# A change to a kernel

A Trainium2 kernel in raw Bass. Each change is traced through the code before it is run; then its result is given, and at the end why.

## The inputs

The reference program's inputs, by name, type and shape:

~~~text
x: float32 [625, 1024]
src: int32 [10625]
dst: int32 [10625]
edge_type_8: int32 [10625]
edge_weight: float32 [10625]
L0_gnn_W: float32 [1024, 1024]
L0_mix_Wq: float32 [1024, 1024]
L0_mix_Wk: float32 [1024, 1024]
L0_mix_Wv: float32 [1024, 1024]
L0_mix_proj: float32 [1024, 256]
L0_ffn_router_w: float32 [1024, 16]
L0_ffn_router_b: float32 [16]
L0_ffn_w_gate: float32 [16, 1024, 1408]
L0_ffn_w_up: float32 [16, 1024, 1408]
L0_ffn_w_down: float32 [16, 1408, 1024]
L0_ffn_sw_gate: float32 [1024, 1408]
L0_ffn_sw_up: float32 [1024, 1408]
L0_ffn_sw_down: float32 [1408, 1024]
L1_gnn_weight: float32 [8, 1024, 1024]
L1_gnn_root: float32 [1024, 1024]
L1_gnn_bias: float32 [1024]
L1_gnn_w_gate: float32 [2048, 1024]
L1_gnn_b_gate: float32 [1024]
L1_mix_Wqkv: float32 [1024, 3072]
L1_mix_bqkv: float32 [3072]
L1_mix_Wout: float32 [1024, 1024]
L1_mix_bout: float32 [1024]
L1_mix_omega: float32 [64, 256]
L1_ffn_w_router: float32 [1024, 8]
L1_ffn_w1: float32 [8, 1024, 64]
L1_ffn_w3: float32 [8, 1024, 64]
L1_ffn_w2: float32 [8, 64, 1024]
L1_ffn_ws1: float32 [1024, 64]
L1_ffn_ws3: float32 [1024, 64]
L1_ffn_ws2: float32 [64, 1024]
~~~

## The kernel

This version passes the check below. Parts that the changes do not touch are left out, as marked.

~~~python
import concourse.bass as bass
from concourse import mybir
ALU = mybir.AluOpType
ACT = mybir.ActivationFunctionType
F32 = mybir.dt.float32
F32R = mybir.dt.float32r
BF16 = mybir.dt.bfloat16
I32 = mybir.dt.int32
U32 = mybir.dt.uint32
U16 = mybir.dt.uint16
I16 = mybir.dt.int16
AX = mybir.AxisListType.X
N, D, T, TP = 625, 1024, 5, 125
NT, H = 628, 314
KD = D // 128
EC = 85
# ... lines 17 to 33 left out
        self.name, self.sem, self.step, self.n, self.at = name, nc.alloc_semaphore(name), step, 0, {}
    def up(self, *keys):
        self.n += self.step
        for k in keys:
            self.at[k] = self.n
        return self.sem, self.step
# ... lines 40 to 50 left out
    def wait_ge(self, sig, *key):
        v = sig.n if not key else sig.at.get(key[0], 0) if self.counting else sig.at[key[0]]
        if v > self.had.get(sig.name, 0):
            self.e.wait_ge(sig.sem, v)
            self.had[sig.name] = v
class Banks:
# ... lines 57 to 65 left out
        for key, got in self.group.items():
# ... lines 67 to 71 left out
    def take(self, key, n=1, wide=1):
        got, at = [], self.next
# ... lines 74 to 84 left out
        for i, b in enumerate(got):
# ... lines 86 to 89 left out
    def before(self, key, i=None):
        return self.need[key][i] if i is not None else [x for y in self.need[key] for x in y]
    def out(self, key, i=0, tag=None):
        self.outs.setdefault((key, i), []).append(tag)
        return self.emptied[self.group[key][i]].sem, 1
    def done(self, key, i=0, tag=None):
        return self.emptied[self.group[key][i]], (key, i, tag)
    def empty(self, key, i=0):
# ... lines 98 to 104 left out
def shares(k):
    return [(0, 112), (112, TP)] if k == TP else [(0, k)]
class Chunk:
    def __init__(self, key, src, n, region, keep=None, pool=False, raw=None, part=0, with_it=()):
        self.key, self.src, self.n, self.region, self.keep, self.pool, self.raw = key, src, n, region, keep, pool, raw
        self.part, self.with_it = part, with_it
class Weights:
    def __init__(self, m):
        self.m, self.all, self.of = m, [], {}
    def add(self, key, src, n, region, **how):
        self.of[key] = len(self.all)
        self.all.append(Chunk(key, src, n, region, **how))
    def add_two(self, keys, src, n, region):
        self.add(keys[0], src, n, region, with_it=keys[1:])
        self.add(keys[1], src, n, region, part=1)
    def place_loads(self, raws, highs):
        mine = [c for c in self.all if c.region == 1]
        last_in, held, load = {}, {}, -1
        for i, c in enumerate(mine):
            if not c.part:
                load += 1
                c.raw = raws[load % len(raws)]
                c.raw_over = last_in.get(c.raw)
            else:
                c.raw = raws[load % len(raws)]
            last_in[c.raw] = c
            c.slot = highs[i % len(highs)]
            c.over, held[c.slot] = held.get(c.slot), c
            at = slice(c.part * c.n, (c.part + 1) * c.n)
            c.at, c.lo, c.hi = self.m[c.raw][:, at], self.m[c.raw + "_l"][:, at], self.m[c.slot][:, 0:c.n]
        self.last_in = last_in | held
    def place(self, raws, rings):
        self.place_loads(raws[1], rings[1])
        for r in (0, 2, 3):
            mine = [c for c in self.all if c.region == r]
            was, held, slot, i = {}, {}, 0, 0
            for c in mine:
                if c.raw is None:
# ... lines 143 to 149 stand in the diff
                c.slot = rings[r][slot % len(rings[r])]
                slot += 1
                c.over, held[c.slot] = held.get(c.slot), c
                c.hi, c.lo = self.m[c.slot + "_h"][:, 0:c.n], self.m[c.slot + "_l"][:, 0:c.n]
        self.rings = rings
    def due(self, key, done, ahead=None):
        i = self.of[key]
        r = self.all[i].region
        end = min(i + (ahead or len(self.rings[r])), len(self.all))
        while self.all[end - 1].region != r:
# ... lines 160 to 165 left out
    def at(self, name, off, n, dt=F32):
        assert off % 32 == 0 and off + n * (2 if dt in (BF16, U16, I16) else 4) <= self.size, (name, off, n)
        return self.nc.alloc_sbuf_tensor_at(name, [128, n], dt, offset=self.base + off)[:, :]
def mm(e, out, l, r, start, stop):
    return e.matmul(out, l, r, start=start, stop=stop, skip_group_check=True)
def mm3(e, outs, L, Rs, start, stop):
    k = len(outs)
    for part, (l, rp) in enumerate(((L[0], 0), (L[0], 1), (L[1], 0))):
        for i in range(k):
            ins = mm(e, outs[i], l, Rs[i][rp], start and part == 0, stop and part == 2)
# ... lines 176 to 196 left out
class Program:
    def __init__(self, nc, a, out):
# ... lines 199 to 206 left out
        self.ei = nc.dram_tensor("scr_ei", (E0 * C0 + 2 * N, D), F32).ap()
# ... lines 208 to 217 left out
        self.ident, self.iota = m["cst"][:, 0:128], m["cst"][:, 128:128 + NT]
# ... lines 219 to 221 left out
    def memory(self, nc):
# ... lines 223 to 232 left out
        def at(name, off, n, dt=F32):
            m[name] = M.at(name, off, n, dt)
# ... lines 235 to 237 left out
        R1, R2, R3, U, W = self.oR1, self.oR2, self.oR3, self.oU, self.oW
        pair("nat", R1, 5120)
        pair("uT", R1, 5024)
        pair("T", R2, 5024)
        at("x", self.oX, 5120)
        for i in range(2):
# ... lines 244 to 251 stand in the diff
        for i, o in enumerate((U + 14144, R3 + 26816, W + 22528)):
            at(f"hs{i}", o, F0, F32R)
        for i in range(5):
# ... lines 255 to 257 left out
        pair("proj", U, 2048)
# ... lines 259 to 273 left out
        for i in range(4):
            for j, n in enumerate(("lh", "ll")):
                at(f"{n}{i}", U + 12640 + (2 * i + j) * 512, 128, F32R)
        at("wsoh", R2, T * EC, BF16)
        at("wssc", R2 + 864, T * EC, BF16)
        at("wst", R2 + 2592, T * EC)
        at("soh", U, T * EC, BF16)
        at("ssc", U + 864, T * EC, BF16)
        at("st1", U + 2592, T * EC)
        at("y", R1, T * D)
        for i, n in enumerate(("s1", "s2")):
            pair(n, R1 + 20480 + i * 8000, 4 * S2)
            at(n, R1 + 20480 + i * 8000 + 4000, 4 * S2)
        pair("s5", R1 + 36480, 4 * TP)
        at("s5", R1 + 38496, 4 * TP)
        for i, n in enumerate(("s3", "s4")):
# ... lines 290 to 309 left out
        at("inv", R1 + 40512, T * 8)
        at("wrow", R3 + 36864, NW * 8)
        rows_at = [R3 + 20480, R3 + 24576] + [R3 + 28672, R3 + 32768] + [R1 + i * 4096 for i in range(4)]
# ... lines 313 to 392 left out
        at("widx", B + 3040, EC, I32)
        at("idx", B + 3392, EC, I32)
        at("dat2", B + 3744, EC * 4)
        S1 = o[0]
        for n in ("srcf", "dstf", "typf", "w", "bk", "blk"):
            small(n, EC)
        small("dat", EC * 4)
        small("gblk", NG)
        small("goff", NG, I32)
        at("ei", R2 + 27776, 3 * EC, I32)
# ... lines 403 to 409 left out
        small("bcol", 7 * 8)
# ... lines 411 to 417 left out
        for i, (n, dt) in enumerate((("gidx", I32), ("gtl", F32), ("gw", F32))):
# ... lines 419 to 422 left out
        small("cb", T * 16, BF16)
# ... lines 424 to 433 left out
    def s(self, name):
        if name not in self.sigs:
            self.sigs[name] = Sig(self.nc, name)
        return self.sigs[name]
    def landed(self, name):
        name = "landed_" + RAWS.get(name, name)
        if name not in self.sigs:
            self.sigs[name] = Sig(self.nc, name, 16)
        return self.sigs[name]
    def weights(self):
        a, m = self.a, self.m
        W = self.W = Weights(m)
        def kept(name, i, n):
            return tuple(m[name + j][:, i * n:(i + 1) * n] for j in ("_h", "_l"))
# ... lines 448 to 456 stand in the diff
            for i in range(4):
                W.add(("W0", h, i), a["W0"][h, i], 1024, 0)
        for k in range(KD):
            W.add(("WvT", k), a["WvT"][k * 128:(k + 1) * 128, :], 1024, 0)
        W.add(("om", 0), a["om"], 512, 0, keep=kept("om", 0, 512))
        W.add(("rw", 0), a["rw"], 1024, 0)
        def unit(i, region):
            kind, f0, z = self.units[i]
            if kind == "gate":
                W.add(("swg", z), a["swg"][z], 1024, region)
            elif kind == "up":
                W.add(("swu", z), a["swu"][z], 1024, region)
            else:
                for i in range(0, self.width[f0], 2):
                    n = min(2, self.width[f0] - i)
                    W.add(("swd", f0, z, i // 2), a["swd"][z][:, (f0 + i) * 512:(f0 + i + n) * 512], n * 512, region)
# ... lines 473 to 506 left out
        for h in range(2):
            for part in (1, 0):
                for i in range(4):
                    if (h, part, i) == (1, 0, 3):
                        W.add(("zgate", h, part, i), a["gate"][part, h, i], 1024, 3, keep=(m["zgp_h"], m["zgp_l"]))
                    else:
                        W.add(("zgate", h, part, i), a["gate"][part, h, i], 1024, 3)
# ... lines 514 to 524 left out
        raw, rawe = [f"wr{i}" for i in range(3)], [f"pr{i}" for i in range(5)]
# ... lines 526 to 559 left out
    def scalar(self, e):
# ... lines 561 to 568 left out
        self.a_high(q, ("rel", 0, 0, 0))
# ... lines 570 to 598 left out
        self.p_keep(q)
        self.p_relations(q)
        self.p_rows(q)
        self.p_gate(q)
# ... lines 603 to 623 stand in the diff
                self.s_store_rows(q, 8, (0, 1, 4, 2, 3))
            if c.key == ("qkv", 1):
                self.s_values(q, 0)
            if c.key[0] == "qkv" and c.key[1] > 9:
# ... lines 628 to 632 left out
            if c.part:
                continue
            if c.raw_over and c.region == 1:
                q.wait_ge(self.s("product"), c.raw_over.key)
            elif c.raw_over:
                q.wait_ge(*self.low(c.raw_over.key))
            elif c.region == 1 and c.raw in ("pr0", "pr1", "pr2"):
                q.wait_ge(self.s("aggregated"), T - 1)
            elif c.region == 1:
                q.wait_ge(self.s("product"), self.last0)
                q.wait_ge(*self.low(self.last0))
            elif c.region == 2:
                for n in {"wr0": ("pr4",), "wr1": ("pr4", "hs2"), "wr2": ("hs2",)}[c.raw]:
                    q.wait_ge(self.s("product"), self.W.last_in[n].key)
            elif c.region == 3:
# ... lines 648 to 654 stand in the diff
        for i, j in shares(TP):
            e.dma_start(ov[i:j, :, 0:512], rows(self.x, T)[i:j, :, 0:512]).then_inc(*self.landed("out0").up(0))
        for t in range(T):
            q.wait_ge(*self.ps.done(("w2", 1), t))
            for i, j in shares(TP):
# ... lines 660 to 665 left out
    def a_high(self, q, key, ahead=None):
        for c in self.W.due(key, self.split, ahead):
            q.wait_ge(self.landed(c.raw), c.key)
            self.a_place(q, c)
            q.e.activation(c.hi, c.at, ACT.Copy).then_inc(*self.s("high").up(c.key))
            self.split += 1
    def a_place(self, q, c):
        if c.over:
            q.wait_ge(self.s("product"), c.over.key)
        elif c.key in (("rw1", 0), ("zgate", 1, 0, 3)):
            q.wait_ge(self.s("x_with"), ("bg", T - 1))
        elif c.key == ("w1", 0):
            q.wait_ge(self.s("summed"), (NW - 1, 1))
        elif c.region == 3:
            q.wait_ge(self.s("product"), ("block", 8, {"ws0": 4, "ws1": 12}[c.slot]))
        elif c.region == 1:
# ... lines 682 to 684 left out
        elif c.region == 2 and c.slot:
            for n in ("pr3",) if c.slot == "ws0" else ("pr3", "pr4"):
                q.wait_ge(self.s("product"), self.W.last_in[n].key)
    def v_low(self, q, key, ahead=None):
        for c in self.W.due(key, self.split, ahead):
            if not c.pool:
                q.wait_ge(self.s("high"), c.key)
                lo, at, hi = c.lo, c.at, c.hi
                if c.key[0] in ("rw", "rw1"):
                    lo, at, hi = (z.rearrange("p (k c) -> p k c", c=128)[:, :, i:i + 16] for z, i in ((c.hi, 16), (c.at, 16), (c.hi, 0)))
                lo_of(q.e, lo, at, hi).then_inc(*self.s("low").up(c.key))
            self.split += 1
# ... lines 697 to 730 left out
    def t_trn(self, q, key, name="T"):
# ... lines 732 to 749 left out
    def t_nat(self, q, name, h, nk, lhs, ready=None, more=(), slot=None, last=None):
# ... lines 751 to 756 left out
        for i in range((nk + 1) // 2):
# ... lines 758 to 763 left out
            for at, (j, t) in enumerate(steps):
# ... lines 765 to 774 left out
                elif at == len(steps) - 1:
# ... lines 776 to 779 left out
    def v_add_x1(self, q, group, h, t):
        c = slice(t * D + h * 512, t * D + (h + 1) * 512)
        q.wait_ge(self.s("product"), (*group, "t", t))
        q.wait_ge(*self.xd)
        tt(q.e, self.x[:, c], self.ps.one(self.ps.group[group][t], TP), self.x[:, c], ALU.add).then_inc(*self.ps.out(group, t))
    def v_add_x(self, q, group, h):
        for t in range(T):
            self.v_add_x1(q, group, h, t)
        self.xd = self.ps.done(group, T - 1)
    def v_stats(self, q, L, t, c):
        o = self.m["st"][0:TP, t * 12 + c * 6:t * 12 + c * 6 + 6]
        i = self.m["x"][0:TP, t * D + c * 512:t * D + (c + 1) * 512]
        q.e.bn_stats(o, i).then_inc(*self.s("stats").up((L, t, c)))
        self.stats_at = (L, t, c)
    def v_aggregate(self, q, t):
        q.wait_ge(self.s("stats"), self.stats_at)
        q.e.bn_aggr(self.m["mv"][0:TP, 2 * t:2 * t + 2], self.m["st"][0:TP, t * 12:(t + 1) * 12]).then_inc(*self.s("deviation").up())
# ... lines 797 to 803 stand in the diff
                self.t_turn_norm(q, 0, t)
            self.t_feature(q, "Wk", o)
        for t in range(2, T):
            self.t_turn_norm(q, 0, t)
        self.ps.held = set()
    def t_feature(self, q, n, o):
        e, m, ps = q.e, self.m, self.ps
        bs = ps.group[n]
        if o == 0:
            for emptied in ps.before(n):
                q.wait_ge(*emptied)
            q.wait_ge(*self.low(("proj", 0)))
        hi, lo = self.t_chunk(q, (n, o))
        for k in range(KD):
            if o == 0 and k == KD // 2:
                q.wait_ge(*self.low(("proj", 1)))
# ... lines 820 to 823 left out
    def t_count(self, q, name, nb, scan):
        e, m, ps = q.e, self.m, self.ps
        tot = scan[0:TP, EC - 1:nb * EC:EC]
# ... lines 827 to 829 left out
        q.wait_ge(self.s("sorted"), (name, "scan"))
        q.wait_ge(self.s("sorted"), "trib")
        mm(e, ps.one(b, TP, 0, nb), m["trib"][0:TP, 0:TP], tot, True, True)
        mm(e, ps.one(b, TP, 64, nb), m["oneb"][0:TP, 0:TP], tot, True, True).then_inc(*self.s("sort_sums").up(name))
    def a_keep(self, q, n, name, pieces=range(4)):
        for i in pieces:
            q.wait_ge(self.s("product"), (n, 2 * i + 1 if n == "Wk" else KD - 1))
# ... lines 837 to 843 left out
    first_chunks = (("proj", 0), ("Wk", 0), ("proj", 1))
    def a_features(self, q):
        for key in self.first_chunks:
            c = self.W.all[self.W.of[key]]
            q.e.dma_start(c.at, c.src).then_inc(*self.landed(c.raw).up(c.key))
        q.wait_ge(self.s("row_of_zeros"), 0)
        q.e.activation(self.m["r1"][0:1, :], self.m["zrow"][0:1, 0:T], ACT.Sqrt).then_inc(*self.s("root").up("table"))
        for i in range(2):
            self.a_high(q, ("proj", i))
        for o in range(KD - 3):
            self.a_high(q, ("Wk", o))
        self.a_high(q, ("Wk", KD - 3))
        self.a_deviation(q, 0)
        self.a_normalize(q, 0, 0)
        self.a_high(q, ("Wk", KD - 2))
        for t in range(1, 3):
            self.a_normalize(q, 0, t)
        self.a_turned_norm(q, 0, 0)
        for t in range(3, T):
            self.a_normalize(q, 0, t)
        self.a_turned_norm(q, 0, 1)
        self.a_keep(q, "Wk", "g", range(2))
        self.a_turned_norm(q, 0, 2)
        self.a_keep(q, "Wk", "g", range(2, 4))
        for t in range(3, T):
            self.a_turned_norm(q, 0, t)
        for t in range(T):
            self.a_norm(q, 0, t)
    def v_features(self, q):
        e, m, S = q.e, self.m, self.s("sorted")
        srcf, dstf, typf, w_, bk, blk = (m[n][0:TP, :] for n in ("srcf", "dstf", "typf", "w", "bk", "blk"))
        e.memset(m["none"], -1.0).then_inc(*S.up("none"))
# ... lines 876 to 887 stand in the diff
        ts(e, blk, srcf, float(TP), None, ALU.is_ge).then_inc(*S.up())
        for j in range(2, T):
            q.wait_ge(S)
# ... lines 891 to 895 left out
        q.wait_ge(self.landed("edge_weight"), 0)
        e.tensor_copy(dat[:, :, 2], w_)
        e.tensor_copy(dat[:, :, 3], typf).then_inc(*S.up("dat"))
        q.wait_ge(self.landed("cst"), 0)
        self.v_buckets(q, T, blk, "wsoh")
# ... lines 901 to 921 stand in the diff
    def v_buckets(self, q, nb, bucket, soh):
        q.wait_ge(self.s("sorted"))
        tt(q.e, self.m[soh][0:TP, :].rearrange("p (b c) -> p b c", b=nb), self.iota[0:TP, 0:nb].unsqueeze(2).to_broadcast([TP, nb, EC]),
           bucket.unsqueeze(1).to_broadcast([TP, nb, EC]), ALU.is_equal).then_inc(*self.s("sorted").up())
    def v_rank(self, q, name, a, b, soh, ssc):
        c = slice(a * EC, b * EC)
        q.wait_ge(self.s("sorted"))
        q.e.tensor_tensor_scan(self.m[ssc][0:TP, c], self.m["oneb"][0:TP, 0:1].to_broadcast([TP, (b - a) * EC]), self.m[soh][0:TP, c],
                               0.0, ALU.mult, ALU.add).then_inc(*self.s("sorted").up((name, "scan")))
    def v_ends(self, q, name, nb, size, scan):
        e, m, ps, S = q.e, self.m, self.ps, self.s("sorted")
# ... lines 933 to 935 left out
        before, total = ps.one(b, TP, 0, nb), ps.one(b, TP, 64, nb)
        own = m[scan][0:TP, EC - 1:nb * EC:EC]
# ... lines 938 to 963 left out
    def v_groups(self, q, end, at, off, unit, key):
        e, S = q.e, self.s("sorted")
        iota = self.iota[0:at.shape[0], 0:NG]
        end = end[0:at.shape[0], :]
# ... lines 968 to 974 left out
    def v_placed(self, q, name, a, b, base):
        e, m, S = q.e, self.m, self.s("sorted")
        soh, ssc, st = {"weighted": ("wsoh", "wssc", "wst"), "related": ("soh", "ssc", "st1")}[name]
        of = lambda n: m[n][0:TP, a * EC:b * EC].rearrange("p (b c) -> p b c", b=b - a)
        st = m[st][0:TP, 0:(b - a) * EC].rearrange("p (b c) -> p b c", b=b - a)
        q.wait_ge(S)
        tt(e, st, of(ssc), base[:, a:b].unsqueeze(2).to_broadcast([TP, b - a, EC]), ALU.add).then_inc(*S.up())
        q.wait_ge(S)
        tt(e, st, st, of(soh), ALU.mult).then_inc(*S.up())
    def v_positions(self, q, name, nb, pos):
        st = self.m[{"weighted": "wst", "related": "st1"}[name]][0:TP, 0:nb * EC]
        q.wait_ge(self.s("sorted"))
        q.e.tensor_reduce(pos, st.rearrange("p (b c) -> p c b", b=nb), AX, ALU.add).then_inc(*self.s("sorted").up())
    def v_index(self, q, pos, tmp, nch, idx, key):
        e, S = q.e, self.s("sorted")
# ... lines 990 to 1000 left out
    def v_sort(self, q, step):
        e, m, S = q.e, self.m, self.s("sorted")
        srcf, dstf, typf, bk, blk = (m[n][0:TP, :] for n in ("srcf", "dstf", "typf", "bk", "blk"))
        dat = m["dat2"][0:TP, :].rearrange("p (c f) -> p c f", f=4)
        if step == 0:
            q.wait_ge(self.s("mix0_sums"), ("qf", 1))
            q.wait_ge(self.s("sorted"))
# ... lines 1008 to 1029 left out
    def p_sort(self, q):
        e, m = q.e, self.m
        q.wait_ge(self.s("sorted"), "none")
        wedges = self.d_wedges.rearrange("(p c) f -> p (c f)", p=128)
        e.dma_start(wedges, m["none"][:, 0:NW * 4]).then_inc(*self.landed("no_edges").up(0))
        self.p_low(q, ("proj", 1))
        self.p_low(q, ("Wk", 1))
        q.wait_ge(self.s("sorted"), "widx")
        q.wait_ge(self.s("sorted"), "dat")
        q.wait_ge(self.landed("no_edges"), 0)
        for c in range(EC):
            if c == 30:
                e.dma_start(self.d_edges.rearrange("(p c) f -> p (c f)", p=128), m["none"]).then_inc(*self.landed("no_edges").up(1))
            to = bass.IndirectOffsetOnAxis(ap=m["widx"][0:TP, c:c + 1].bitcast(U32), axis=0)
            e.indirect_dma_start(self.d_wedges, to, m["dat"][0:TP, 4 * c:4 * c + 4], None).then_inc(*self.landed("weighted_edges").up(c))
        q.wait_ge(self.landed("weighted_edges"), EC - 1)
        q.wait_ge(self.landed("no_edges"), 1)
        e.dma_start(m["se"], wedges).then_inc(*self.landed("sorted_edges").up(0))
    def p_scatter(self, q, part):
        q.wait_ge(self.s("sorted"), "goff")
        for c in range(part * 10, min(part * 10 + 10, EC)):
            to = bass.IndirectOffsetOnAxis(ap=self.m["idx"][0:TP, c:c + 1].bitcast(U32), axis=0)
            q.e.indirect_dma_start(self.d_edges, to, self.m["dat2"][0:TP, 4 * c:4 * c + 4], None).then_inc(*self.landed("edges").up(c))
    def layernorm_of(self, L):
        return ([self.m["xn"][0:TP, t * D:(t + 1) * D] for t in range(T)] if L == 1 else
                [self.m[f"lnx{t}"][0:TP, :] for t in range(T)] if L in (0, 2) else [self.m[f"lnt{t}"][0:TP, :] for t in range(T)]), L == 0
    def T_free(self, q, L):
        if L == 1:
            q.wait_ge(self.s("A_low"), T - 1)
        elif L == 2:
            q.wait_ge(self.s("product"), self.last1)
        elif L == 3:
            q.wait_ge(self.s("product"), ("zgate", 1, 1, 3))
    def t_layernorm(self, q, L):
        for t in range(T):
# ... lines 1065 to 1068 left out
        key = ("ln", L, t)
# ... lines 1070 to 1076 left out
    def a_deviation(self, q, L, a=0, b=T):
        q.wait_ge(self.s("deviation"), (L, "var", a))
        q.e.activation(self.m["r1"][0:TP, a:b], self.m["r0"][0:TP, a:b], ACT.Sqrt).then_inc(*self.s("root").up((L, a)))
    def a_norm(self, q, L, t):
        q.wait_ge(self.s("normalized"), (L, t))
        q.wait_ge(*self.low(("Wk", 1)))
        q.wait_ge(*self.low(("Wk", KD - 1)))
        q.e.activation(rows(self.m["nat_h"][0:TP, :], T)[:, t, :], self.layernorm_of(L)[0][t], ACT.Copy).then_inc(*self.s("norm_high").up((L, t)))
    def a_normalize(self, q, L, t):
        m = self.m
        q.wait_ge(self.s("deviation"), (L, "shift", 3 if L and t > 2 else 0))
        q.e.activation(self.layernorm_of(L)[0][t], rows(self.x, T)[:, t, :], ACT.Identity, bias=m["shift"][0:TP, t:t + 1],
                       scale=m["nrm"][0:TP, t:t + 1]).then_inc(*self.s("normalized").up((L, t)))
    def a_layernorm(self, q, L):
        self.a_deviation(q, L, 0, 3)
        for t in range(2):
            self.a_normalize(q, L, t)
        if L == 1:
            self.a_normalize(q, L, 2)
        self.a_turned_norm(q, L, 0)
        if L == 1:
            self.a_turned_norm(q, L, 1)
            self.a_turned_norm(q, L, 2)
        self.a_deviation(q, L, 3, T)
        if L == 1:
            self.a_normalize(q, L, 4)
        elif L == 2:
            self.a_normalize(q, L, 2)
            self.a_normalize(q, L, 4)
            for t in (1, 2):
                self.a_turned_norm(q, L, t)
        else:
            self.a_normalize(q, L, 2)
            self.a_turned_norm(q, L, 1)
            self.a_normalize(q, L, 4)
            self.a_turned_norm(q, L, 2)
        for t in range(3, T):
            self.a_turned_norm(q, L, t)
    def a_turned_norm(self, q, L, t):
        ps = self.ps
        Th = self.m["T_h"].rearrange("p (k n) -> p k n", k=KD)
        q.wait_ge(self.s("turned_norm"), (L, t))
        self.T_free(q, L)
        for j in range(2):
            src = ps.one(ps.group["ln", L, t][j], 128, 0, 4 * TP).rearrange("p (k n) -> p k n", k=4)
            q.e.activation(Th[:, 4 * j:4 * j + 4, t * TP:(t + 1) * TP], src, ACT.Copy).then_inc(*ps.out(("ln", L, t), j, "high"))
    def v_variance(self, q, L, a, b):
        S = self.s("deviation")
        q.wait_ge(S)
        ts(q.e, self.m["r0"][0:TP, a:b], self.m["mv"][0:TP, 2 * a + 1:2 * b:2], EPS, None, ALU.add).then_inc(*S.up((L, "var", a)))
    def v_deviation(self, q, L, a, b):
        e, m = q.e, self.m
        S = self.s("deviation")
        r0, r1, r2, rs, shift = (m[n][0:TP, a:b] for n in ("r0", "r1", "r2", "nrm", "shift"))
        q.wait_ge(self.s("root"), (L, a))
        e.reciprocal(r2, r1).then_inc(*S.up())
        q.wait_ge(S)
        tt(e, r1, r2, r2, ALU.mult).then_inc(*S.up())
        q.wait_ge(S)
        tt(e, r1, r1, r0, ALU.mult).then_inc(*S.up())
        q.wait_ge(S)
        ts(e, r1, r1, -0.5, 1.5, ALU.mult, ALU.add).then_inc(*S.up())
        q.wait_ge(S)
        tt(e, rs, r2, r1, ALU.mult).then_inc(*S.up())
        q.wait_ge(S)
        stt(e, shift, m["mv"][0:TP, 2 * a:2 * b:2], -1.0, rs, ALU.mult, ALU.mult).then_inc(*S.up((L, "shift", a)))
# ... lines 1143 to 1147 left out
        key = ("ln", L, t)
# ... lines 1149 to 1152 left out
            q.wait_ge(*self.ps.done(key, j, "high"))
            lo_of(q.e, Tl[c], src, Th[c]).then_inc(*self.ps.out(key, j, "low"))
    def v_no_nodes(self, q, L):
        self.T_free(q, L)
# ... lines 1157 to 1166 stand in the diff
                self.v_keep(q, "Wk", "g", range(2 * t - 4, 2 * t - 2))
            self.v_turned_norm(q, 0, t)
        for t in range(T):
            self.v_norm_low(q, t)
    def v_layernorm(self, q, L):
        self.v_variance(q, L, 3, T)
# ... lines 1173 to 1175 left out
        self.v_deviation(q, L, 3, T)
# ... lines 1177 to 1201 left out
    def t_mix0(self, q):
        e, m, ps = q.e, self.m, self.ps
        S = self.s("mix0_sums")
        q.wait_ge(*ps.done("Wk", 3, "low"))
# ... lines 1206 to 1215 left out
        ps.take("Wq", 4)
        for o in range(KD):
            self.t_feature(q, "Wq", o)
# ... lines 1219 to 1229 left out
        q.wait_ge(*ps.done("Wq", 3, "low"))
# ... lines 1231 to 1241 left out
        for k in range(KD):
# ... lines 1243 to 1248 left out
            ins.then_inc(*self.s("product").up(("WvT", k)))
# ... lines 1250 to 1252 left out
        q.wait_ge(self.s("sorted"), "ones")
# ... lines 1254 to 1262 left out
        key = ("num", h, t)
# ... lines 1264 to 1285 left out
    def a_mix0(self, q):
# ... lines 1287 to 1300 left out
        for h in range(2):
            for i in range(4):
                self.a_high(q, ("W0", h, i))
            for t in range(T):
                q.wait_ge(self.s("product"), ("W0", h, "t", t))
                e.activation(self.spread(h, t)[0], ps.one(ps.group["W0", h][t], TP), ACT.Copy).then_inc(*ps.out(("W0", h), t, "high"))
        for k in range(KD):
            self.a_high(q, ("WvT", k))
        for i in range(4):
            q.wait_ge(self.s("product"), ("WvT", KD - 1))
# ... lines 1311 to 1325 left out
        group, h, src, x0, x1, hi, lo = piece
        key = (*group, h)
# ... lines 1328 to 1337 left out
        group, h, src, x0, x1, hi, lo = piece
        key = (*group, h)
# ... lines 1340 to 1344 left out
    def v_mix0(self, q):
# ... lines 1346 to 1362 left out
        for h in range(2):
# ... lines 1364 to 1366 left out
            for t in range(T):
                hi, lo = self.spread(h, t)
                q.wait_ge(*ps.done(("W0", h), t, "high"))
                lo_of(e, lo, ps.one(ps.group["W0", h][t], TP), hi).then_inc(*ps.out(("W0", h), t, "low"))
        for k in range(KD):
            self.v_low(q, ("WvT", k))
            if k < T:
                q.wait_ge(self.s("product"), ("W0", 1, 3))
                e.memset(m["Aw"][0:TP, k * NT:(k + 1) * NT], 0.0).then_inc(*self.s("zeros").up("Aw"))
# ... lines 1376 to 1395 left out
        key = ("num", h, t)
# ... lines 1397 to 1399 left out
        self.xd = self.ps.done(key)
# ... lines 1401 to 1416 left out
    def a_adjacency(self, q):
        e, m, ps = q.e, self.m, self.ps
        for c in range(NW):
# ... lines 1420 to 1422 left out
            if c < 4:
                q.wait_ge(self.s("sorted"), "goff")
# ... lines 1425 to 1428 left out
    def v_targets(self, q, c):
        if c < 14:
            q.wait_ge(self.s("sorted"), "idx")
            q.wait_ge(self.s("product"), ("W0", 1, 3))
# ... lines 1433 to 1435 left out
    def v_adjacency(self, q):
        e, m, ps, regs = q.e, self.m, self.ps, self.regs
        for g in range(NG):
# ... lines 1439 to 1442 left out
            if g % 8 == 0:
                q.wait_ge(self.s("sorted"), "off")
# ... lines 1445 to 1448 left out
            else:
                q.wait_ge(self.s("zeros"), "Aw")
# ... lines 1451 to 1453 left out
    def p_adjacency(self, q):
# ... lines 1455 to 1457 left out
        q.wait_ge(self.s("sorted"), "idx")
        for c in range(NW):
            if c > 11:
                q.wait_ge(self.s("sources_weighted"), ("low", c - 12))
            elif c > 6:
                q.wait_ge(self.s("product"), ("W0", 1, 3))
# ... lines 1464 to 1488 left out
    def v_spread(self, q):
# ... lines 1490 to 1496 left out
        for t in range(T):
# ... lines 1498 to 1503 left out
            for h in range(2):
                c = slice(t * D + h * 512, t * D + (h + 1) * 512)
                q.wait_ge(self.s("aggregated"), ("half", t, h))
                q.wait_ge(*self.xd)
# ... lines 1508 to 1514 left out
        self.xd = ps.done(("agg", T - 1), 1)
# ... lines 1516 to 1569 left out
        e, m, ps, S = q.e, self.m, self.ps, self.s("routed")
# ... lines 1571 to 1580 left out
            ins = ts(e, lt, src, m["bcol"][:, 32:33], None, ALU.add) if R == 0 else e.tensor_copy(lt, src)
# ... lines 1582 to 1625 left out
    def v_chosen(self, q):
        e, m, S = q.e, self.m, self.s("routed")
# ... lines 1628 to 1637 left out
        tt(e, m["cb"][0:TP, :], m["o1"][0:TP, :], m["o2"][0:TP, :], ALU.add).then_inc(*S.up((0, "chosen")))
    def v_places(self, q, step):
        e, m, ps, S = q.e, self.m, self.ps, self.s("routed")
# ... lines 1641 to 1650 left out
        if step == 7:
# ... lines 1652 to 1655 left out
            ts(e, sdp, self.iota[0:TP, 0:2 * T], float(TP), m["bcol"][0:TP, 33:34], ALU.mult, ALU.add).then_inc(*S.up())
# ... lines 1657 to 1672 left out
        for t in {8: (0, 1), 9: (2, 3), 10: (4,)}.get(step, ()):
            c = slice(t * D, (t + 1) * D)
            q.wait_ge(*self.xd)
# ... lines 1676 to 1871 left out
        hi, _, src = self.entered(x, j)
# ... lines 1873 to 1879 left out
        hi, lo, src = self.entered(x, j)
# ... lines 1881 to 1887 left out
        hi, _, src = self.turned(x, j)
# ... lines 1889 to 1893 left out
        hi, lo, src = self.turned(x, j)
# ... lines 1895 to 1962 left out
        def add(z, t):
            if not z and t > 2:
                q.wait_ge(self.s("combined_by_gpsimd"), 2 * t + 1)
            self.v_add_x1(q, ("swd", f0, z), z, t)
            q.wait_ge(*self.ps.done(("swd", f0, z), t))
            self.v_stats(q, 2, t, z)
            if z:
                self.v_aggregate(q, t)
# ... lines 1971 to 1977 left out
        self.xd = self.ps.done(("swd", f0, 1), T - 1)
# ... lines 1979 to 1984 left out
    def v_combine(self, q, t):
        m = self.m
        c = slice(t * D, (t + 1) * D)
        for k in range(2):
# ... lines 1989 to 1991 left out
            q.wait_ge(*self.xd)
            stt(q.e, self.x[:, c], m[f"yg{i % 7}"][0:TP, :], m["vs"][0:TP, i:i + 1], self.x[:, c], ALU.mult, ALU.add).then_inc(*self.s("combined").up(i))
            self.xd = self.s("combined"), i
    def p_experts(self, q):
# ... lines 1996 to 1998 left out
        for i in range(2 * T):
            q.wait_ge(*self.normalized(1, i // 2))
            to = bass.IndirectOffsetOnAxis(ap=m["sdi"][0:TP, i:i + 1].bitcast(U32), axis=0)
            e.indirect_dma_start(self.ei[:, :], to, m["xn"][0:TP, (i // 2) * D:(i // 2 + 1) * D], None).then_inc(*self.landed("placed").up(i))
        for x in range(E0):
# ... lines 2004 to 2007 left out
            e.dma_start(m["xin"][0:C0, :], self.ei[x * C0:(x + 1) * C0, :]).then_inc(*self.landed("tokens").up(x))
# ... lines 2009 to 2042 left out
        key = ("sum", g)
# ... lines 2044 to 2080 left out
    def v_sum(self, q, g):
        m, ps = self.m, self.ps
        if g % 8 == 0:
            q.wait_ge(self.s("sorted"), "goff")
# ... lines 2085 to 2138 left out
        for j, key in ((0, ("rel", 0, 1, 2)), (1, ("rel", 0, 1, 3))):
# ... lines 2140 to 2242 left out
        key = ("k", p, s)
# ... lines 2244 to 2253 left out
        key = ("q", p, s)
# ... lines 2255 to 2264 left out
        key = ("kv", p, s)
# ... lines 2266 to 2278 left out
        key = ("kw", p, s)
# ... lines 2280 to 2288 left out
        key = ("out", p, s)
# ... lines 2290 to 2302 left out
    def feature_of(self, kind, p, s):
        m = self.m
        rows_ = TP if kind == "k" else 128
        dst, et = ("kp" if kind == "k" else "qp") + str(s), m["et0" if kind == "k" else "et1"]
        return dst, (lambda z, c: z[0:rows_, c]), et
    def a_feature(self, q, kind, p, s):
        e, m, ps = q.e, self.m, self.ps
        dst, cut, et = self.feature_of(kind, p, s)
# ... lines 2311 to 2314 left out
        for i, (c, src) in enumerate(self.pieces(kind, p, s)):
            shape = two if kind == "q" else (lambda z: z)
            e.activation(shape(cut(et, c)), src, ACT.Exp).then_inc(*self.s("feature").up((kind, p, s, i)))
            e.activation(shape(cut(m[dst + "_h"], c)), src, ACT.Exp).then_inc(*ps.out((kind, p, s), i))
    def v_feature(self, q, kind, p, s):
        m, ps = self.m, self.ps
        dst, cut, et = self.feature_of(kind, p, s)
# ... lines 2322 to 2325 left out
        lo_of(q.e, cut(m[dst + "_l"], c), cut(et, c), cut(m[dst + "_h"], c)).then_inc(*self.s("feature_low").up((kind, p, s)))
    def a_z(self, q, nm, p):
# ... lines 2328 to 2334 left out
        q.wait_ge(self.landed("bcol"), 0)
# ... lines 2336 to 2405 left out
        hi, _, src = self.va(p)
# ... lines 2407 to 2413 left out
        hi, lo, src = self.va(p)
# ... lines 2415 to 2443 left out
    def v_out(self, q, p, s):
        num, den = ((slice(0, 64), slice(64, 128)), (slice(64, 128), slice(0, 64)))[s]
        rt = two(self.m["rt"][:, 0:NT])
        q.wait_ge(self.s("attention_sums"), ("out", p, s))
        if p:
            q.wait_ge(self.s("attended"), p - 1)
        ts(q.e, rt[num], self.ps.two(self.ps.group["out", p, s][0], den), 1e-6, None, ALU.add).then_inc(*self.ps.out(("out", p, s), 0, "den"))
# ... lines 2451 to 2459 left out
    def v_attention(self, q):
        e, m, ps = q.e, self.m, self.ps
        self.v_low(q, ("qkv", 8))
        self.v_z(q, "zk", 0)
        self.v_low(q, ("qkv", 0))
# ... lines 2465 to 2467 left out
        for i, (j, v) in enumerate((("h", 1.0), ("l", 0.0))):
            vz = m["va_" + j][0:TP, :].rearrange("p (t z c) -> p t z c", t=T, z=4)
            e.memset(vz[:, :, 1:3, :].bitcast(F32), v).then_inc(*self.s("halves_of_va").up(i))
        for p in range(8):
# ... lines 2472 to 2475 left out
            if p:
                self.v_out(q, p - 1, 1)
# ... lines 2478 to 2480 left out
            self.v_low(q, ("qkv", 9 + p) if p < 7 else ("root", 0, 0))
# ... lines 2482 to 2485 left out
            self.v_feature(q, "q", p, 1)
            if p == 7:
                break
# ... lines 2489 to 2496 stand in the diff
            self.v_part(q, k)
        self.v_kw(q, 7, 1)
        self.v_part(q, 0)
        self.v_out(q, 7, 0)
        self.v_part(q, 1)
        self.v_low(q, ("root", 0, 1))
        self.v_part(q, 6)
        self.v_out(q, 7, 1)
        self.v_over(q, 7)
        self.v_low(q, ("root", 0, 2))
# ... lines 2507 to 2517 left out
    def part(self, kh, t):
# ... lines 2519 to 2522 left out
    def jobs(self, n):
        two_of = lambda g, lhs, start, tag=None: [(g, i, lhs(i), start, tag) for i in range(2)]
        return {"B11": two_of("Y", lambda i: self.part(0, i), True) + [("V", 0, self.part(0, 4), True, None)],
                "T1": two_of("Z", lambda i: self.mixed("s1", i), True),
                "T2": two_of("Y", lambda i: self.mixed("s2", i), False, "p1"),
                "B21": two_of("X", lambda i: self.part(1, i), True) + [("V", 0, self.part(1, 4), False, None)],
                "T3": two_of("Y", lambda i: self.mixed("s3", i), False, "u2") + [("V", 1, self.part(0, 4), True, None)],
                "B22": two_of("Z", lambda i: self.mixed("s4", i), False, "c22") + [("V", 1, self.mixed("s5", 0, TP), False, None)],
                "T4": two_of("Y", lambda i: self.part(1, i + 2), False, "u3")}[n]
# ... lines 2532 to 2537 left out
    def t_blocks(self, q, r):
# ... lines 2539 to 2542 left out
        for s, (n, j) in enumerate(STEPS):
# ... lines 2544 to 2612 left out
        hi, src, _ = self.block(r, s)
# ... lines 2614 to 2624 left out
        hi, src, lo = self.block(r, s)
# ... lines 2626 to 2633 left out
        elif n in ("T1", "T2") and (n, j) != ("T1", 0):
# ... lines 2635 to 2664 left out
        for g, n, tag, step, at, (h, t) in ((("V", 0, None, 9, 2, (0, 4)), ("V", 1, None, 11, 2, (1, 4)), ("Y", 0, "c21", 13, 0, (0, 2)), ("Y", 1, "c21", 13, 1, (0, 3))) if r == 8 else ()):
# ... lines 2666 to 2761 left out
        S = self.s("edge_columns")
# ... lines 2763 to 2781 left out
        S = self.s("counts")
# ... lines 2783 to 2802 left out
    def p_relations(self, q):
        e, m = q.e, self.m
        q.wait_ge(self.landed("edges"), EC - 1)
# ... lines 2806 to 2817 left out
        S = self.s("mixed")
# ... lines 2819 to 2824 left out
        S = self.s("mixed")
# ... lines 2826 to 2828 left out
        S, z = self.s("mixed"), self.m["s5"].rearrange("p (k n) -> p k n", k=4)
# ... lines 2830 to 2847 left out
        for b, key, slot in self.blocks():
# ... lines 2849 to 2864 left out
        for b, key, slot in self.blocks():
# ... lines 2866 to 2939 left out
        key = ("turned_u", t)
# ... lines 2941 to 3011 left out
        self.xd = self.s("gated"), (1, T - 1)
# ... lines 3013 to 3086 left out
    def v_ffn(self, q):
# ... lines 3088 to 3122 left out
        for h in range(2):
            for i in range(3):
                self.v_low(q, ("w2", h, i))
            self.v_add_x(q, ("w2", h), h)
    def v_weighted(self, q):
        e, m, S = q.e, self.m, self.s("routed")
# ... lines 3129 to 3138 left out
def _arrays(i):
    import numpy as np
    f = {k: np.asarray(v) for k, v in i.items()}
    def cb(W):
        k, n = W.shape[0] // 128, W.shape[1] // 128
        return W.reshape(k, 128, n, 128).transpose(2, 1, 0, 3).reshape(n, 128, k * 128)
    def padc(W, n):
        return np.concatenate([W, np.zeros((W.shape[0], n - W.shape[1]), W.dtype)], axis=1)
    def twice(W):
        return cb(padc(np.concatenate([padc(W, 16), W], axis=1), 128))[0]
    def quarters(W):
        k = W.shape[0] // 256
        return W.reshape(k, 2, 128, 2, 512).transpose(3, 0, 2, 1, 4).reshape(2, k, 128, 1024)
    def by_half(W):
        k = W.shape[0] // 128
        return W.reshape(k, 128, 2, 512).transpose(2, 1, 0, 3).reshape(2, 128, k * 512)
    def by_two(W):
        e, k, n = W.shape
        return W.reshape(e, k // 256, 2, 128, n).transpose(0, 1, 3, 2, 4).reshape(e, k // 256, 128, 2 * n)
    cst = np.zeros((128, 128 + NT), np.float32)
    cst[:, 0:128] = np.eye(128)
    cst[:, 128:128 + NT] = np.arange(NT)[None, :]
    tri = np.triu(np.ones((128, 128), np.float32), 1)
    sel = np.zeros((128, NF1 * 128), np.float32)
# ... lines 3163 to 3165 left out
    half = np.full((64, 256), -0.5, np.float32)
    om = f["L1_mix_omega"]
    om2 = np.concatenate([np.concatenate([om, half], axis=0), np.concatenate([half, om], axis=0)], axis=1)
    bc = np.zeros((128, 56), np.float32)
    bqkv = f["L1_mix_bqkv"]
    bc[:, 0:16] = bqkv[0:2048].reshape(16, 128).T
    bc[:, 40:48] = bqkv[2048:].reshape(8, 128).T
    bc[:, 33] = np.arange(128)
    bc[0:16, 32] = f["L0_ffn_router_b"]
    w1 = f["L1_ffn_w1"].transpose(1, 0, 2).reshape(D, 512)
    w3 = f["L1_ffn_w3"].transpose(1, 0, 2).reshape(D, 512)
# ... lines 3177 to 3186 stand in the diff
        "rel": np.stack([quarters(W) for W in (*f["L1_gnn_weight"], f["L1_mix_Wqkv"][:, 2 * D:])]), "root": quarters(f["L1_gnn_root"]),
        "gate": np.stack([quarters(W) for W in f["L1_gnn_w_gate"].reshape(2, D, D)]),
        "brow": np.broadcast_to(np.stack([f["L1_gnn_bias"], f["L1_mix_bout"], f["L1_gnn_b_gate"], bqkv[2 * D:]])[:, None, :], (4, TP, D)),
        "Wqkv": cb(f["L1_mix_Wqkv"]), "Wout": quarters(f["L1_mix_Wout"]),
        "rw1": twice(f["L1_ffn_w_router"]), "w1": cb(w1), "w3": cb(w3), "w13": cb(w13)[0], "w2": by_half(w2),
        "sel": sel,
    }
    return {k: np.ascontiguousarray(v) for k, v in r.items()}
def kernel(**inputs):
# ... lines 3196 to 3201 left out
    for name, v in _arrays(inputs).items():
        arrays[f"in_{name}"] = v
        args[name] = nc.dram_tensor(f"in_{name}", v.shape, _mybir.dt.from_np(v.dtype), kind="ExternalInput").ap()
# ... lines 3205 to 3208 left out
~~~

## The check

Each version is built for the chip and then run in the instruction-level simulator with its race detector on. The run must end, and the outputs must be finite and agree with the reference within bounds. A version can fail by a data race, a semaphore race, a deadlock, NaN or inf, wrong values, a read of memory that it has not written, or a refusal by the build. The simulator fills memory that was never written with NaN and refuses most reads of bytes that still belong to an earlier tile.

## Change 1, to the kernel above

~~~diff
--- before.py
+++ after.py
@@ -143,7 +143,7 @@
                     c.raw = raws[r][i % len(raws[r])]
                     i += 1
                 c.raw_over, was[c.raw] = was.get(c.raw), c
-                c.at = self.m[c.raw][:, c.part * c.n:(c.part + 1) * c.n]
+                c.at = self.m[c.raw][:, 0:c.n]
                 if c.keep:
                     c.hi, c.lo, c.over, c.slot = *c.keep, None, None
                     continue
@@ -244,8 +244,8 @@
             pair(f"ws{i}", W + i * 8192, 1024)
         for i in range(3):
             at(f"wr{i}", W + 16384 + i * 4096, 1024)
-        for i in (0, 1, 2, 4, 6):
-            at(f"wk{i}", R1 + i * 4096, 1024 if i < 2 else 2048)
+        for i in range(KD):
+            at(f"wk{i}", R1 + i * 4096, 1024)
         for i, o in enumerate((R1 + 4096, R1 + 15360, R1 + 26624, W, W + 11264)):
             at(f"pr{i}", o, 2 * F0)
             at(f"pr{i}_l", o, 2 * F0, F32R)
@@ -448,9 +448,8 @@
         for i in range(2):
             W.add(("proj", i), a["proj"][i], 1024, 0, keep=kept("proj", i, 1024))
             W.add(("Wk", i), a["Wk"][i], 1024, 0, raw=f"wk{i}")
-        for o in range(2, KD, 2):
-            W.add(("Wk", o), a["Wk_two"][o // 2 - 1], 1024, 0, raw=f"wk{o}", with_it=(("Wk", o + 1),))
-            W.add(("Wk", o + 1), a["Wk_two"][o // 2 - 1], 1024, 0, raw=f"wk{o}", part=1)
+        for o in range(2, KD):
+            W.add(("Wk", o), a["Wk"][o], 1024, 0, raw=f"wk{o}")
         for o in range(KD):
             W.add(("Wq", o), a["Wq"][o], 1024, 0)
         for h in range(2):
@@ -603,21 +602,22 @@
     def sync(self, e):
         q = Line(e, self.counting)
         a, m = self.a, self.m
-        for i, n in enumerate(("src", "dst", "edge_type_8")):
-            e.dma_start(m["ei"][0:TP, i * EC:(i + 1) * EC], a[n].rearrange("(p c) -> p c", p=TP)).then_inc(*self.landed(n).up(0))
-        e.dma_start(m["cst"][:, 128:176], a["cst"][:, 128:176]).then_inc(*self.landed("cst").up(0))
-        e.dma_start(m["w"][0:TP, :], a["edge_weight"].rearrange("(p c) -> p c", p=TP)).then_inc(*self.landed("edge_weight").up(0))
-        e.dma_start(m["tri"], a["tri"]).then_inc(*self.landed("tri").up(0))
         for c in self.W.all:
             if c.key in self.first_chunks:
                 continue
+            if c.key == ("Wk", 4):
+                for i, n in enumerate(("src", "dst", "edge_type_8")):
+                    e.dma_start(m["ei"][0:TP, i * EC:(i + 1) * EC], a[n].rearrange("(p c) -> p c", p=TP)).then_inc(*self.landed(n).up(0))
+                e.dma_start(m["cst"][:, 128:176], a["cst"][:, 128:176]).then_inc(*self.landed("cst").up(0))
+                e.dma_start(m["w"][0:TP, :], a["edge_weight"].rearrange("(p c) -> p c", p=TP)).then_inc(*self.landed("edge_weight").up(0))
+                e.dma_start(m["tri"], a["tri"]).then_inc(*self.landed("tri").up(0))
+            if c.key == ("Wk", 7):
+                e.dma_start(m["bcol"], a["bcol"]).then_inc(*self.landed("bcol").up(0))
             if c.key == ("Wk", 6):
                 for i, j in ((0, 128), (176, 128 + NT)):
                     e.dma_start(m["cst"][:, i:j], a["cst"][:, i:j]).then_inc(*self.landed("cst_all").up(0))
-                e.dma_start(m["bcol"], a["bcol"]).then_inc(*self.landed("bcol").up(0))
-            for t, n in {("Wk", 2): ((0, 2),), ("Wk", 4): ((2, 2), (4, 1))}.get(c.key, ()):
-                for i, j in shares(TP):
-                    e.dma_start(m["x"][i:j, t * D:(t + n) * D], a["x"][i:j, t * D:(t + n) * D]).then_inc(*self.landed(f"x{t}").up(0))
+            for t in {("Wk", 2): (0,), ("Wk", 3): (1, 2), ("Wk", 5): (3, 4)}.get(c.key, ()):
+                e.dma_start(m["x"][:, t * D:(t + 1) * D], a["x"][t]).then_inc(*self.landed(f"x{t}").up(0))
             if c.key == ("qkv", 8):
                 self.s_blocks(q)
             if c.key == ("qkv", 9):
@@ -648,7 +648,7 @@
                 q.wait_ge(self.s("product"), ("block", 8, 3))
             if c.key == ("wg", 0, 4):
                 q.wait_ge(self.landed("placed"), 2 * T - 1)
-            dst = m[c.raw][:, 0:c.src.shape[1]] if c.region == 1 or c.with_it else c.at
+            dst = m[c.raw][:, 0:c.src.shape[1]] if c.region == 1 else c.at
             e.dma_start(dst, c.src).then_inc(*self.landed(c.raw).up(c.key, *c.with_it))
         ov = self.out.rearrange("(t p) d -> p t d", p=TP)
         q.wait_ge(*self.ps.done(("w2", 0), T - 1))
@@ -797,7 +797,7 @@
     def t_features(self, q):
         self.ps.held = set(self.ps.take("Wk", 4))
         for o in range(KD):
-            if o == 2:
+            if o == 5:
                 self.t_count(q, "weighted", T, self.m["wssc"])
             for t in {6: (0,), 7: (1,)}.get(o, ()):
                 q.wait_ge(self.landed("cst_all"), 0)
@@ -876,12 +876,17 @@
         e.memset(m["ones"].bitcast(F32), 1.0).then_inc(*S.up("ones"))
         e.memset(m["oneb"], 1.0).then_inc(*S.up("oneb"))
         e.memset(m["zrow"], 0.0).then_inc(*self.s("row_of_zeros").up(0))
+        for i in range(2):
+            self.v_low(q, ("proj", i))
+        self.v_stats0(q, 0)
+        self.v_low(q, ("Wk", 1))
+        for t in range(1, 3):
+            self.v_stats0(q, t)
+        self.v_low(q, ("Wk", 2))
         q.wait_ge(self.landed("src"), 0)
         e.tensor_copy(srcf, m["ei"][0:TP, 0:EC]).then_inc(*S.up("srcf"))
         q.wait_ge(self.landed("dst"), 0)
         e.tensor_copy(dstf, m["ei"][0:TP, EC:2 * EC]).then_inc(*S.up("dstf"))
-        for i in range(2):
-            self.v_low(q, ("proj", i))
         q.wait_ge(self.landed("edge_type_8"), 0)
         e.tensor_copy(typf, m["ei"][0:TP, 2 * EC:]).then_inc(*S.up("typf"))
         q.wait_ge(S, "srcf")
@@ -901,21 +906,22 @@
         self.v_rank(q, "weighted", 0, T, "wsoh", "wssc")
         q.wait_ge(self.landed("tri"), 0)
         e.tensor_copy(m["trib"], m["tri"]).then_inc(*S.up("trib"))
-        self.v_low(q, ("Wk", 1))
-        for t in range(2):
+        self.v_low(q, ("Wk", 3))
+        for t in range(3, T):
             self.v_stats0(q, t)
+        self.xd = self.s("stats"), self.stats_at
+        self.v_variance(q, 0, 0, T)
+        self.v_deviation(q, 0, 0, T)
+        self.v_low(q, ("Wk", 4))
         end, base = self.v_ends(q, "weighted", T, 128 * GC, "wssc")
         self.v_placed(q, "weighted", 0, T, base)
+        self.v_low(q, ("Wk", KD - 3))
         self.v_positions(q, "weighted", T, bk)
         self.v_index(q, bk, w_, NW, m["widx"], "widx")
-        for t in range(2, T):
-            self.v_low(q, ("Wk", t))
-            self.v_stats0(q, t)
-        self.xd = self.s("stats"), self.stats_at
         self.v_layernorm0(q)
         self.v_groups(q, end, m["o2"][0:1, 0:NG], m["off"][0:1, :], NT, "off")
     def v_stats0(self, q, t):
-        q.wait_ge(self.landed(f"x{t // 2 * 2}"), 0)
+        q.wait_ge(self.landed(f"x{t}"), 0)
         for c in range(2):
             self.v_stats(q, 0, t, c)
         self.v_aggregate(q, t)
@@ -1157,10 +1163,7 @@
         for n in ("T_h", "T_l"):
             q.e.memset(self.m[n].rearrange("p (k n) -> p k n", k=KD)[:, :, N:NT].bitcast(I32), 0)
     def v_layernorm0(self, q):
-        self.v_variance(q, 0, 0, T)
-        self.v_deviation(q, 0, 0, T)
-        for o in range(KD - 3, KD - 1):
-            self.v_low(q, ("Wk", o))
+        self.v_low(q, ("Wk", KD - 2))
         self.v_no_nodes(q, 0)
         for t in range(T):
             if t in (2, 3):
@@ -2489,8 +2492,8 @@
             self.v_low(q, ("qkv", 1 + p))
             self.v_kw(q, p, 0)
             self.v_z(q, "zq", p + 1)
+            self.v_out(q, p, 0)
             self.v_kw(q, p, 1)
-            self.v_out(q, p, 0)
         self.v_over(q, 6)
         self.v_kw(q, 7, 0)
         for k in (4, 5):
@@ -3177,10 +3180,10 @@
     w13 = np.concatenate([f["L1_ffn_ws1"], f["L1_ffn_ws3"]], axis=1)
     w2 = np.concatenate([f["L1_ffn_w2"].reshape(512, D), np.zeros((64, D), np.float32), f["L1_ffn_ws2"]], axis=0)
     r = {
-        "x": f["x"].reshape(T, TP, D).transpose(1, 0, 2).reshape(TP, T * D), "cst": cst, "tri": tri, "src": f["src"], "dst": f["dst"], "edge_type_8": f["edge_type_8"],
+        "x": np.concatenate([f["x"].reshape(T, TP, D), np.zeros((T, 128 - TP, D), np.float32)], axis=1), "cst": cst, "tri": tri, "src": f["src"], "dst": f["dst"], "edge_type_8": f["edge_type_8"],
         "edge_weight": f["edge_weight"], "bcol": bc, "om": om2,
         "proj": f["L0_mix_proj"].reshape(2, 4, 128, 256).transpose(0, 2, 1, 3).reshape(2, 128, 1024),
-        "Wk": cb(f["L0_mix_Wk"])[0:2], "Wk_two": cb(f["L0_mix_Wk"])[2:].reshape(3, 2, 128, D).transpose(0, 2, 1, 3).reshape(3, 128, 2 * D), "Wq": cb(f["L0_mix_Wq"]), "WvT": f["L0_mix_Wv"].T, "W0": quarters(f["L0_gnn_W"]),
+        "Wk": cb(f["L0_mix_Wk"]), "Wq": cb(f["L0_mix_Wq"]), "WvT": f["L0_mix_Wv"].T, "W0": quarters(f["L0_gnn_W"]),
         "rw": twice(f["L0_ffn_router_w"]), "swg": cb(f["L0_ffn_sw_gate"]), "swu": cb(f["L0_ffn_sw_up"]),
         "swd": by_half(f["L0_ffn_sw_down"]), "wg": by_two(f["L0_ffn_w_gate"]), "wu": by_two(f["L0_ffn_w_up"]),
         "wd": by_two(f["L0_ffn_w_down"][:, 0:F0 - 128]), "wd_last": f["L0_ffn_w_down"][:, F0 - 128:],
~~~

### Trace

1. Hunks in order.
 - `place`: `c.at` loses its part offset.
 - `memory`: eight `wk{i}` of 1024 fp32 at `R1 + i * 4096` replace five.
 - `weights`: `Wk` 2 to 7 are loaded singly, with no `with_it`.
 - `sync`: the edge DMAs move from the head to before `("Wk", 4)`. `bcol` moves to `("Wk", 7)`. The `x` loads become one per tile, on five semaphores. `dst` loses `or c.with_it`.
 - `t_features`: `t_count` moves from o == 2 to o == 5.
 - `v_features`: splits and statistics move before the edge copies. `v_variance` and `v_deviation` move ahead of `v_ends`, `v_placed` and `v_positions`.
 - `v_stats0`: the semaphore name becomes `x{t}`.
 - `v_layernorm0`: variance, deviation and one split leave.
 - `v_attention`: `v_out(q, p, 0)` goes before `v_kw(q, p, 1)`.
 - `_arrays`: `x` is padded to [5, 128, 1024], and `Wk` is one array of 8.

2. Do the Wk buffers fit? wk0 is at R1+0..4096, wk3 at R1+12288..16384 and wk7 at R1+28672..32768. The old wk6 held 2048 fp32 at R1+24576, which also ended at R1+32768. The footprint is the same. `a["Wk"][o]` is [128, 1024] and `c.at` is `[:, 0:1024]`, so the shapes agree. `("Wk", 0)` on the scalar queue reads `c.src`, which is `a["Wk"][0]` and still exists.

3. Does the lost part offset break a paired chunk? The printed `add_two` chunks that use `part` get `c.at` in `place_loads` when their region is 1, and that line is unchanged. The users of `add_two` are left out. The old `or c.with_it` in `dst` served the Wk pairs, which are gone. The printed lines show no fault.

4. Are the `x` loads consistent? The destination `m["x"][:, t*1024:(t+1)*1024]` is 128 rows by 1024, and so is the source `a["x"][t]`. Keys 0, 1, 2, 3, 4 are loaded before Wk 2, 3, 3, 5, 5. `v_stats0` waits for `landed(f"x{t}")`, and each name gets its one increment. Partitions 125 to 127 receive zeros, which harms nothing printed.

5. Can the delayed edge loads hang Vector? Before `src`, Vector needs proj 0 and 1, x0, Wk 1, x1, x2 and Wk 2, plus look-ahead. `due` covers `i + len(self.rings[r])`. The ring line is left out, but ws pairs of 8192 bytes below `W + 16384` point to two slots. `v_low(("Wk", 2))` then covers Wk 2 and 3. High Wk 3 waits for product Wk 1, which Tensor reaches at o == 1, before any `t_count`. The sync queue issues the Wk and edge loads without a printed wait. No cycle.

6. Does the root exchange deadlock? Scalar runs `a_high(("Wk", 5))` before `a_deviation`. That brings the splits up to Wk 6, and Wk 6 waits for product Wk 4. Product Wk 4 needs low Wk 4. `v_low(("Wk", 3))`, which covers Wk 3 and 4, stands before `v_variance`, so low Wk 4 exists before Vector waits for `root`. Tensor's o == 4 comes before the `t_count` at 5. The exchange completes.

7. Does `v_ends` get its sums? Tensor at o == 5 waits for `(name, "scan")` and `"trib"`. Both increments precede `v_low(("Wk", 3))` on Vector. Wk 4's product needs nothing later, so `sort_sums` arrives. The count bank is still taken after the four Wk banks and before any `ln` bank, so the order of takes is unchanged. No hang here either.

8. What did the old place of `v_variance` order? The sort scratch sits in R2: `wsoh` at R2+0..850, `wssc` at R2+864..1714 and `wst` at R2+2592..4292. `pair("T", R2, 5024)` starts at the same R2, and 5024 = 8 * 628. With 4-byte elements a T_h row is 2512 bytes. `a_turned_norm(q, 0, 0)` writes `Th[:, 0:4, 0:125]`, that is R2+0..500 for k = 0 and R2+2512..3012 for k = 1. These cross `wsoh` and `wst`. With 2-byte elements k = 0 would still cross `wsoh`.

9. Who reads those bytes on Vector? `v_placed` reads `of(soh)`, which is `wsoh`, and reads and writes `st`, which is `wst`. `v_positions` reads `wst`. In the old code these came before `v_variance`. The chain ran variance, `root`, `shift`, `normalized`, the Tensor turn, `turned_norm`, then Scalar's write of T_h, so every scratch read was ordered before it.

10. Is there another chain in the new code? Vector now emits `(0, "shift", 0)`, then `v_low(("Wk", 4))`, then `v_ends`, `v_placed`, `v_low(("Wk", 5))` and `v_positions`. Scalar after `shift` does `a_normalize(0, 0)`, `a_high(("Wk", 6))`, normalize 1 and 2, then `a_turned_norm(0, 0)`.
 - `a_high(("Wk", 6))` splits up to Wk 7, which waits for product Wk 5. With two slots, low Wk 5 comes from `v_low(("Wk", 4))`, before `v_placed`.
 - Tensor at o == 6 waits for `cst_all` and turns tile 0 before feature 6, so low Wk 6 is not required.
 - `T_free` has branches for L 1, 2 and 3 only. L = 0 waits for nothing.
 - A wait through a reused PSUM bank would at most cover `v_ends`, which is still before `v_placed`.
 Even with one slot, the low Wk 5 wait would leave `v_positions` unordered. The body of `t_turn_norm` is left out. No printed wait orders Scalar's T_h write after Vector's scratch accesses. The engines have separate instruction streams and meet only through semaphores, as the Trainium skill's architecture page says, so queue placement gives no order.

11. Are the other R2 users safe? `ei` is at R2+27776, inside T_l if elements are 4 bytes. T_l is written by Vector's `v_no_nodes` and `v_turned_norm`, which come after the copies from `ei`. Each copy raises `sorted`, which later steps wait for. The Wk buffers in R1 are guarded in `a_norm` by `low(("Wk", KD - 1))`.

12. Does the swapped `v_out` hang? `v_out(q, p, 0)` waits for `("out", p, 0)` in `attention_sums`. The tensor order between `out` and `kw` is left out, so nothing can be decided there. The arithmetic does not depend on the order.

13. The forecast weighs step 10 highest: Scalar's activation into T_h against Vector's `tt(e, st, st, of(soh), ALU.mult)` and the reduce of `wst`. It is unordered by every printed wait, though a left-out wait in `t_turn_norm` could close it. The loads, splits and count exchange trace through without a cycle. A data race is the likeliest first failure.

Verdict before the run: it fails with a data race (chance of passing: 43 in 100).

### Result

The version failed with a data race.

~~~text
RaceCondition: Single-core race (core 0)
WRITE(T_h_53) without proper synchronization with prior op READ(wsoh_147) which is DVE instruction #64, but this WRITE is only synchronized with DVE instructions through #48.
Prior Instruction I-19716 : DVE TensorTensor wait:S[sorted]>=28 out=[dt.float32@wst_149_set:[[425, 125], [1, 425]]] in=[dt.float32@wst_149_set:[[425, 125], [1, 425]], dt.bfloat16@wsoh_147_set:[[425, 125], [1, 425]]] op=AluOpType.mult  update:S[sorted]++1
Current Instruction I-15672 : ACT Activation wait:S[turned_norm]>=1 out=[dt.float32r@T_h_53_set:[[5024, 128], [628, 4], [1, 125]]] in=[dt.float32@ps_set+2560:[[4096, 128], [1, 500]], 0, 1, 0] func=ActivationFunctionType.Copy  update:S[bank5_emptied]++1
~~~

## Trying a fix

Step 10 found this: ACT's `T_h` write follows only DVE #48, while `v_placed`'s multiply reading `wsoh` is #64. `T_free` must supply the missing L = 0 wait; `sorted` at `"widx"` follows `v_positions` too, covering the `wst` reduce and every later turned tile.

~~~diff
--- before.py
+++ after.py
@@ -1061,5 +1061,7 @@
                 [self.m[f"lnx{t}"][0:TP, :] for t in range(T)] if L in (0, 2) else [self.m[f"lnt{t}"][0:TP, :] for t in range(T)]), L == 0
     def T_free(self, q, L):
-        if L == 1:
+        if L == 0:
+            q.wait_ge(self.s("sorted"), "widx")
+        elif L == 1:
             q.wait_ge(self.s("A_low"), T - 1)
         elif L == 2:
~~~

Scalar now reaches T_h only after Vector's last scratch read. Vector's way to `"widx"` needs the highs of Wk 5 and 6, which Scalar makes before its first turned tile, and `sort_sums`, which Tensor gives at o == 5. No cycle appears there. In `v_no_nodes` the wait names an earlier Vector signal. The chief remaining risk is the swapped `v_out` in `v_attention`, whose Tensor order is left out; it could hang. Chance of passing: 77 in 100.

The patched version passed the check.

The pass bears out the cause and the forecast's finding of no cycle; the patched version was not run on a chip. It cures the fault: the write is now ordered after the scratch reads. `"widx"` is raised in `v_index`, whose body is left out, so the wait asks for slightly more order than the `wst` reduce needs. The forecast's highs of Wk 5 and 6 assume two slots, a left-out line. The swapped `v_out` did not hang here, though no run tested it alone.

## Why change 1 failed

The rule is that where a buffer is laid over another, the bytes that they share may be written only where a wait, or a chain of waits, orders the write after every other engine's earlier uses of those bytes. It comes from the code and the message. The Trainium skill's architecture page agrees: engines run in parallel, meet only through semaphores, and unsynchronized access to the same memory is a real hazard.

Before the change, `v_variance` and `v_deviation` ran after `v_index`, so the chain to `turned_norm` carried the order.

A chip would be exposed too: an early T_h write would corrupt edge positions, depending on timing (not run).

The trace in hindsight. Step 10 decided it, on the byte ranges of step 8, and both hold. The float32r type in the message settles the 4-byte condition of step 8.

Left-out lines carried part of steps 3, 5, 6, 7, 10 and 12: the callers of `add_two`, the ring line, the bank taken in `t_count`, the body of `t_turn_norm` and the tensor order around `out`. The message settles the `t_turn_norm` doubt, since it shows no wait there that reaches the `v_placed` multiply. The patched version passes with the swapped `v_out` in place, so that swap does not fail the check.

To carry over. When a change moves the start of a cross-engine chain earlier on one queue, list the buffers that the chain's writes overlay, and check that a wait or a chain of waits still orders each such write after every access to those buffers now left behind the chain's start.
